# A change to a kernel

A Trainium2 kernel in Tile. Each change is traced through the code before it is run; then its result is given, and at the end why.

## The inputs

From the reference program:

~~~python
kernel_name = 'mk_conv_preact_d4_conv_nchw64_d9e0af'
~~~

The reference program's inputs, by name, type and shape:

~~~text
x: float32 [16, 64, 128, 128]
L0_conv_conv_w: float32 [64, 64]
L2_conv_W: float32 [64, 64, 3, 3]
L2_conv_b: float32 [64]
L3_conv_w_bin: float32 [64, 64, 3, 3]
L3_conv_w1x1: float32 [64, 64, 1, 1]
L3_conv_b1x1: float32 [64]
L3_conv_gamma: float32 [64]
L3_conv_beta: float32 [64]
~~~

## The kernel

This version passes the check below. Parts that the changes do not touch are left out, as marked.

~~~python
from collections import deque
from contextlib import ExitStack
import numpy as np
import concourse.bass as bass
import concourse.tile as tile
from concourse import mybir
from concourse._compat import with_exitstack
F32 = mybir.dt.float32
AF = mybir.ActivationFunctionType
ALU = mybir.AluOpType
AX = mybir.AxisListType
B, C, H, W = 16, 64, 128, 128
P = 128
HW = H * W
HH = H // 2
NP = H // 2
R = 8
NS = HH // R
EARLY = 3
CP = 4
GN_EPS = 1e-5
BN_EPS = 1e-5
TO_SLOTS = [(0, 0, 1, 0), (0, 1, 0, 0), (0, 1, 1, 1), (1, 0, 0, 1), (1, 0, 1, 2), (1, 1, 0, 2)]
TO_PAIRS = [(0, 0, 0, 1), (0, 0, 1, 0), (0, 1, 0, 0), (1, 0, 1, 2), (1, 1, 0, 2), (1, 1, 1, 1)]
PLANE = NP * W
def single(table, n):
    for o in range(2):
        planes = [i for m, i, half, _ in table if (m, half) == (n, o)]
        if len(planes) == 1:
            return o, planes[0]
NAMES = [("I", P), ("same", P), ("all", P), ("gavg", P), ("gmean", P), ("bnavg", P), ("Id", C), ("q", 1),
         ("keep0", 1), ("keep1", 1), ("left", 1), ("right", 1), ("I3", 3 * P), ("lower", 1), ("upper", 1), ("half", 2)]
AT = {}
K_END = 0
# ... lines 35 to 38 left out
    def __init__(self, tc, engine):
        self.tc, self.engine = tc, engine
    def __getattr__(self, name):
        call = getattr(self.engine, name)
        def ordered(*args, **kwargs):
            return self.tc.keep_in_program_order(call(*args, **kwargs))
        return ordered
# ... lines 46 to 49 left out
    def put(name, a):
        k[:, AT[name][0]:AT[name][1]] = a
    same = ch[:, None] == ch[None, :]
# ... lines 53 to 72 left out
def tile_kernel(ctx: ExitStack, tc: tile.TileContext, x, cw_h, w2_t, b2, wbin_t, w1_t, b1, gamma, beta, consts, out):
    nc = tc.nc
    pe, dve, act, sp, pool = (InOrder(tc, e) for e in (nc.tensor, nc.vector, nc.scalar, nc.sync, nc.gpsimd))
    PSUM = bass.MemoryType.PSUM
    cpool = ctx.enter_context(tc.tile_pool(name="cpool", bufs=1))
    dram = ctx.enter_context(tc.tile_pool(name="dram", bufs=1, space=bass.MemoryType.DRAM))
    small = ctx.enter_context(tc.tile_pool(name="small", bufs=4))
    kc = cpool.tile([P, K_END], F32, name="kc")
    def k(name):
        return kc[:, AT[name][0]:AT[name][1]]
    def const(shape, name):
        return cpool.tile(shape, F32, name=name)
    cwh = const([P, C], "cwh")
    b2_sb, b1_sb, gamma_sb, beta_sb = (const([P, 1], n) for n in ("b2_sb", "b1_sb", "gamma_sb", "beta_sb"))
    bn_sum = cpool.tile([P, B * NS], F32, name="bn_sum")
    bn_sq = cpool.tile([P, B * NS], F32, name="bn_sq")
    x2_d = [dram.tile([W + (2 * C + 1) * PLANE], F32, name=f"x2_d{b}") for b in range(B)]
    x3_d = [dram.tile([C * HW], F32, name=f"x3_d{b}") for b in range(B)]
    y_d = [dram.tile([C * HW], F32, name=f"y_d{b}") for b in range(B)]
    def flat(ap):
        return ap.rearrange("p j w -> p (j w)")
    def halves(d, h, r0, n):
        v = d[0:C * HW].rearrange("(c r) -> c r", r=HW)
        return v[:, (h * HH + r0) * W:(h * HH + r0 + n) * W]
    def pairs(d, s):
        return d.rearrange("(c j s w) -> c j s w", j=NP, s=2, w=W)[:, :, s, :]
    def planes(d, shift=0):
        return d[W + shift:W + shift + 2 * C * PLANE].rearrange("(p j w) -> p j w", j=NP, w=W)
    wpool = ctx.enter_context(tc.tile_pool(name="wpool", bufs=1))
    xin = ctx.enter_context(tc.tile_pool(name="xin", bufs=2))
    work = ctx.enter_context(tc.tile_pool(name="work", bufs=2))
    ring = ctx.enter_context(tc.tile_pool(name="ring", bufs=2))
    stp = ctx.enter_context(tc.tile_pool(name="stp", bufs=2))
    ps_two = ctx.enter_context(tc.tile_pool(name="ps_two", bufs=2, space=PSUM))
    ps_one = ctx.enter_context(tc.tile_pool(name="ps_one", bufs=1, space=PSUM))
    ps_po = ctx.enter_context(tc.tile_pool(name="ps_po", bufs=1, space=PSUM))
    ps_g = ctx.enter_context(tc.tile_pool(name="ps_g", bufs=1, space=PSUM))
    ps_sm = ctx.enter_context(tc.tile_pool(name="ps_sm", bufs=1, space=PSUM))
    def sv(name, n=1):
        return small.tile([P, n], F32, tag=name, name=name)
    def cols(o):
        return slice(o * C, (o + 1) * C)
    last = [1]
    def small_product(dst, wt, src):
        for o in (1 - last[0], last[0]):
            pe.matmul(dst[cols(o)], wt[:, cols(o)], src, start=True, stop=True)
        last[0] = o
    bank = ps_sm.tile([P, 512], F32, name="bank")
    turn = [0]
    def sm(n, rows=P):
        if n > 8:
            return bank[0:rows, P:P + n]
        turn[0] = (turn[0] + 1) % 16
        return bank[0:rows, 8 * turn[0]:8 * turn[0] + n]
    xw = wpool.tile([P, W // 2, C + 1, 2], F32, name="xw")
    pool.memset(xw[:, :, C, :], 1.0)
    wb = ring.tile([P, (R + 1) * W + 2], F32, tag="v2", name="wb", bufs=3)
    wb = wb[0:C, 0:9 * C].rearrange("p (y x c) -> p y x c", y=3, x=3)
    w1 = ring.tile([P, R + 2, W], F32, tag="v3", name="w1")[0:C, 0, 0:C]
    sp.dma_start(kc[:, 0:P], consts[:, 0:P])
    pool.dma_start(kc[:, P:K_END], consts[:, P:K_END])
    for t, src in ((wb, wbin_t), (w1, w1_t), (cwh, cw_h)):
        pool.dma_start(t, src)
    junk = wpool.tile([P, R * W], mybir.dt.bfloat16, name="junk")
    wbd = wpool.tile([P, P], F32, name="wbd")
    pool.memset(wbd, 0.0)
    w2 = wpool.tile([P, 3, 3, P], F32, name="w2")
    w3 = wpool.tile([P, 3, 3, P], F32, name="w3")
    pool.memset(w3, 0.0)
    xh = wpool.tile([P, 3, R + 2, W + 2], F32, name="xh")
    pool.memset(xh, 0.0)
    pool.memset(w2, 0.0)
    for t, src in ((b2_sb, b2), (b1_sb, b1), (gamma_sb, gamma), (beta_sb, beta)):
        pool.dma_start(t, src)
    for slot, i, o, ky in TO_SLOTS:
        pool.dma_start(w2[i * C:(i + 1) * C, slot, :, o * C:(o + 1) * C], w2_t[:, ky])
    w0 = wpool.tile([P, P], F32, name="w0")
    pool.memset(w0, 0.0)
    diffs, twins = {}, {}
    for name in ("d2", "d3"):
        diffs[name] = wpool.tile([P, 2, CP, W + 2], F32, name=name)
        pool.memset(diffs[name], 0.0)
        twins[name] = wpool.tile([P, 2, CP, W + 2], F32, name=f"q{name}")
        pool.memset(twins[name], 0.0)
    def weights_of_layer_3(ky):
        pw = bank[C:P, 512 - 3 * C:512].rearrange("p (k c) -> p k c", k=3)
        for kx in range(3):
            pe.matmul(pw[:, kx, :], wb[:, ky, kx, :], w1, start=True, stop=True)
        for slot, i, o, kk in TO_PAIRS:
            if kk == ky:
                act.copy(w3[i * C:(i + 1) * C, slot, :, o * C:(o + 1) * C], pw)
    wm = wpool.tile([P, 3, P], F32, name="wm")
    packed = {}
    def other_weights():
        for n in range(2):
            o = 1 - single(TO_SLOTS, n)[0]
            pool.tensor_copy(wm[:, :, cols(o)], w2[:, n, :, cols(o)])
        for name, w, table in (("pk2", w2, TO_SLOTS), ("pk3", w3, TO_PAIRS)):
            dve.tensor_add(w[:, 2], w[:, 0], w[:, 1])
            packed[name] = wpool.tile([P, 2, C], F32, name=name)
            for n in range(2):
                o, i = single(table, n)
                for kx, half in ((1, i), (0, 1 - i)):
                    pool.tensor_copy(
                        packed[name][half * C:(half + 1) * C, n], w[i * C:(i + 1) * C, n, kx, o * C:(o + 1) * C]
                    )
    now = [0]
    chains = []
    turn_of = [0]
    VECTOR, TENSOR = 1, 0
    def when(who):
        while turn_of[0] % 2 != who:
            yield
    def tick():
        turn_of[0] += 1
        for c in list(chains):
            if next(c, chains) is chains:
                chains.remove(c)
    def rstd(mE, r, me, eps=0.0, root=None):
        dve.tensor_copy(me, mE)
        nv, va = sv("nv"), sv("va")
        dve.scalar_tensor_tensor(nv, me[:, 0:1], me[:, 0:1], me[:, 1:2], op0=ALU.mult, op1=ALU.subtract)
        pool.tensor_scalar(va, nv, -1.0, eps, op0=ALU.mult, op1=ALU.add)
        pool.tensor_tensor(r, va, k("half")[:, 0:1], op=ALU.pow)
        if root is not None:
            pool.tensor_tensor(root, va, k("half")[:, 1:2], op=ALU.pow)
        yield
    def coefficients(st, put, back=None):
        s2 = sv("s2", 2)
        dve.tensor_reduce(s2, st, axis=AX.X, op=ALU.add)
# ... lines 203 to 218 left out
    def gram_chain(b, pg):
        gs = stp.tile([P, C + 1], F32, tag="gs", name=f"gs_{b}", bufs=2)
# ... lines 221 to 234 left out
        g = stp.tile([P, C + 1], F32, tag="g", name=f"g_{b}", bufs=1)
# ... lines 236 to 239 left out
        junk0 = stp.tile([P, C], F32, tag="junk0", name=f"junk0_{b}", bufs=1)
# ... lines 241 to 255 left out
        dd = stp.tile([P, 2, C], F32, tag="dd", name=f"dd_{b}", bufs=1)
# ... lines 257 to 264 left out
        t0 = stp.tile([P, C], F32, tag="t0", name=f"t0_{b}", bufs=1)
        dve.scalar_tensor_tensor(t0, pr[:, 0:C], vv[:, 0:1], g[:, 0:C], op0=ALU.mult, op1=ALU.subtract)
        cs = stp.tile([P, 2, C], F32, tag="cs", name=f"cs_{b}", bufs=1)
        for s in range(2):
            dve.scalar_tensor_tensor(cs[:, s, :], pr[:, C:2 * C], vv[:, 1:2], t0, op0=ALU.mult, op1=ALU.subtract)
        rc = stp.tile([P, C], F32, tag="rc", name=f"rc_{b}", bufs=1)
# ... lines 271 to 283 left out
        ad = stp.tile([P, C], F32, tag="ad", name=f"ad_{b}", bufs=1)
        dve.scalar_tensor_tensor(ad, pq, r2, k("Id"), op0=ALU.mult, op1=ALU.add)
        abd = stp.tile([P, P], F32, tag="abd", name=f"abd_{b}", bufs=EARLY + 3)
        dve.tensor_add(abd, wbd, k("I"))
# ... lines 288 to 295 left out
        pp = stp.tile([P, 2, C], F32, tag="pp", name=f"pp_{b}", bufs=1)
# ... lines 297 to 304 left out
        pk = sm(1)
# ... lines 306 to 322 left out
        co = stp.tile([P, 5], F32, tag="co1", name=f"co1_{b}", bufs=EARLY + 3)
# ... lines 324 to 326 left out
        lead[b] = abd, co
    def gram_product(pg, w, first, end):
        s = w % 2
        pe.matmul(
            pg[s * C:(s + 1) * C, :], xw[:, w // 2, 0:C, s], xw[:, w // 2, :, s],
            start=(w < first + 2), stop=(w >= end - 2),
        )
        last[0] = s
    def rows_to_columns(b, m, t):
        act.copy(
            xw[:, :, m * C // 8:(m + 1) * C // 8, :].rearrange("p w c t -> p c w t"),
            t.rearrange("p c (w t) -> p c w t", t=2),
        )
    rows = []
    def first_gram():
        pg = ps_g.tile([P, CP, W], F32, tag="g", name="pg_0")[:, 0, 0:C + 1]
        src = []
# ... lines 344 to 346 left out
        for m in range(NS):
            t = ring.tile([P, 2, CP, W], F32, tag="x3", name=f"x_first_{m}", bufs=NS + 2)
# ... lines 349 to 352 left out
        for m in range(NS + 1):
            if m < NS:
                two = ps_two.tile([P, 2, CP, W], F32, tag="two", name=f"turned_{m}").rearrange("p a j w -> p (a j) w")
# ... lines 356 to 364 left out
        for m in range(NS):
            t = ring.tile([P, C // 8, W], F32, tag="x3", name=f"xr_1_{m}", bufs=NS + 2)
            sp.dma_start(t, x[1].rearrange("c h w -> h c w")[:, m * C // 8:(m + 1) * C // 8, :])
            rows.append(t)
        for link, _ in enumerate(gram_chain(0, pg)):
            if link in (2, 3, 4, 5, 6):
                rows_to_columns(1, link - 2, rows[link - 2])
    class Gram:
        first, last = 2, NS + 2
        def __init__(self, b):
            self.b, self.xr, self.w, self.parts = b, {}, 0, 0
        def at(self, i, q):
            b = self.b
            n = 4 * (i - NS) + q
            self.part({1: 44, 5: 42, 9: 42}.get(n, 0))
            if n == 10:
                chains.append(gram_chain(b, self.pg))
            if i == 2 and q == 0:
                for m in range(3):
                    self.load(m)
            m = {11: 0, 13: 1, 15: 2, 19: 3, 21: 4, 23: 5, 27: 6, 31: 7}.get(4 * i + q)
            if m is not None:
                rows_to_columns(b, m, self.xr.pop(m))
                if m + 3 < NS:
                    self.load(m + 3)
        def part(self, n):
# ... lines 391 to 393 left out
            if self.b <= 2 * EARLY:
                if self.w == 0:
                    self.pg = ps_g.tile([P, CP, W], F32, tag="g", name=f"pg_{self.b}")[:, 0, 0:C + 1]
# ... lines 397 to 404 left out
        def load(self, m):
            t = xin.tile([P, C // 8, W], F32, tag="xr", name=f"xr_{self.b}_{m}", bufs=3)
            sp.dma_start(t, x[self.b].rearrange("c h w -> h c w")[:, m * C // 8:(m + 1) * C // 8, :])
            self.xr[m] = t
# ... lines 409 to 424 left out
    class Front:
        first, last = -3, NS
        def __init__(self, b):
            self.b, self.xs, self.po, self.x2 = b, {}, {}, {}
            self.four = b >= EARLY
            self.st = stp.tile([P, 2, NS], F32, tag="st2", name=f"st2_{b}")
        def chunk(self, i):
            return xh[:, (self.b * NS + i) % 3]
        def normalized(self, dst, src, rows=slice(0, P)):
            act.activation(dst, src, AF.Identity, bias=self.co[rows, 1:2], scale=self.co[rows, 0:1])
        def load(self, i):
            b = self.b
            t = xin.tile([P, R, W], F32, tag="x", name=f"x_{b}_{i}")
            for h in range(2):
                sp.dma_start(flat(t[h * C:(h + 1) * C]), halves(x[b].rearrange("c h w -> (c h w)"), h, i * R, R))
            self.xs[i] = t
        def mix_four(self, i, g):
            pool, tag = ((ps_po, "po"), (ps_g, "g"))[g]
            po = pool.tile([P, CP, W], F32, tag=tag, name=f"po_{self.b}_{i}_{g}")
            t = self.xs[i][:, g * CP:(g + 1) * CP, :]
            for h in range(2):
                beside.append((po[cols(h)], self.abd[cols(h), cols(h)], t[cols(h)], True, True))
            self.po[i, g] = po
        def mix(self, i, g):
            if self.b == 0 and (i, g) in ((0, 1), (1, 0)):
                po = ps_two.tile([P, 2, CP, W], F32, tag="two", name=f"po_0_{i}_{g}")[:, 0]
            else:
                po = ps_po.tile([P, CP, W], F32, tag="po", name=f"po_{self.b}_{i}_{g}")
            small_product(po, self.abd, self.xs[i][:, g * CP:(g + 1) * CP, :])
            self.po[i, g] = po
        def prepare(self, i, g):
            po = self.po[i, g]
            self.normalized(self.chunk(i)[:, 1 + g * CP:1 + (g + 1) * CP, 1:1 + W], po)
            if g == 0 and i > 0:
                self.normalized(self.chunk(i - 1)[:, R + 1, 1:1 + W], po[:, 0, :])
            if g == 1 and i + 1 < NS:
                self.normalized(self.chunk(i + 1)[:, 0, 1:1 + W], po[:, CP - 1, :])
        def at(self, i, q):
            b = self.b
            if q == 0:
                if i == -3:
                    self.xe = xin.tile([P, W], F32, tag="xe", name=f"xe_{b}", bufs=1)
                    sp.dma_start(self.xe[lo], x[b][:, HH, :])
                    sp.dma_start(self.xe[hi], x[b][:, HH - 1, :])
                    sp.dma_start(x2_d[b][0:W].rearrange("(p w) -> p w", p=1), w0[0:1, 0:W])
                if i + 3 < NS and i + 3 not in self.xs:
                    self.load(i + 3)
                if -1 <= i < NS - 1:
                    self.prepare(i + 1, 1)
                if 1 <= i:
                    self.store(i - 1)
                    act.activation(
                        junk.rearrange("p (j w) -> p j w", w=W), self.x2.pop(i - 1), AF.Square,
                        accum_out=self.st[:, 1, i - 1:i],
                    )
                if i == NS:
                    chains.append(coefficients(self.st, lambda co: coefs2.update({b: co}), b2_sb))
            if q == 1 and -2 <= i < NS - 2:
                if i == -2:
                    self.abd, self.co = lead.pop(b)
                if i == -2 and not self.four:
                    self.pe = ps_g.tile([P, CP, W], F32, tag="g", name=f"pe_{b}")[:, 0, :]
                    small_product(self.pe, self.abd, self.xe)
                if self.four:
                    for g in range(2):
                        self.mix_four(i + 2, g)
                    self.xs.pop(i + 2)
                else:
                    self.mix(i + 2, 0)
            if q == 3 and i == -2 and self.four:
                self.pe = ps_po.tile([P, CP, W], F32, tag="po", name=f"pe_{b}")[:, 0, :]
                small_product(self.pe, self.abd, self.xe)
            if (i, q) == ((-1, 0) if self.four else (-2, 2)):
                nc.gpsimd.memset(self.chunk(0)[lo, 0, :], 0.0)
                self.normalized(self.chunk(0)[hi, 0, 1:1 + W], self.pe[hi], hi)
                self.pel = small.tile([P, W], F32, tag="pel", name=f"pel_{b}", bufs=1)
                self.normalized(self.pel[lo], self.pe[lo], lo)
            if q == 2:
                if i == NS - 2:
                    nc.gpsimd.memset(self.chunk(NS - 1)[hi, R + 1, :], 0.0)
                    act.copy(self.chunk(NS - 1)[lo, R + 1, 1:1 + W], self.pel[lo])
            if 0 <= i < NS:
                self.sobel(i, q)
            if q == 2 and -2 <= i < NS - 2:
                self.prepare(i + 2, 0)
            if q == 3 and -2 <= i < NS - 2 and not self.four:
                self.mix(i + 2, 1)
                self.xs.pop(i + 2)
        def sobel(self, i, q):
            b = self.b
            v = self.chunk(i)
            if q == "first of 0":
                self.u = work.tile([P, R + 1, W + 2], F32, tag="u", name=f"u_{b}_{i}")
                self.e = work.tile([P, R, W + 2], F32, tag="e", name=f"e_{b}_{i}", bufs=1)
# ... lines 519 to 541 left out
        def store(self, i):
            d = planes(x2_d[self.b]).rearrange("(c s) j w -> c s j w", s=2)
            for h in range(2):
                for s in range(2):
                    j0 = (h * HH + i * R) // 2
                    sp.dma_start(
                        d[:, s, j0:j0 + R // 2, :],
                        self.x2[i][h * C:(h + 1) * C].rearrange("p (j s) w -> p s j w", s=2)[:, s],
                    )
    def by_parity(t):
        if isinstance(t, tuple):
            return t
        v = t[:, 0:R, :].rearrange("p (j s) w -> p s j w", s=2)
        return v[:, 0], v[:, 1], t[:, 1:R + 1, :].rearrange("p (j s) w -> p s j w", s=2)[:, 1]
    def difference(name, n, t, m=CP):
        even, odd, after = by_parity(t)
        dve.tensor_sub(diffs[name][:, n, 0:m, 1:1 + W], (after if n else even)[:, 0:m], odd[:, 0:m])
    def taps(o, p, wts, srcs, pad=0):
        made = []
        for kx in (1, 0, 2):
            o0, o1 = (0, W) if kx == 1 else (1, W) if kx == 0 else (0, W - 1)
            for wt, src in zip(wts, srcs):
                made.append((
                    p[cols(o), :, o0:o1], wt[:, kx, cols(o)], src[:, :, o0 + kx - 1 + pad:o1 + kx - 1 + pad]
                ))
        return made
    held = [deque(), deque()]
    def emit(o):
        dst, wt, src, start, stop = held[o].popleft()
        pe.matmul(dst, wt, src, start=start, stop=stop)
        last[0] = o
    sparse, beside = [], []
    def mixing():
        i = now[0] - starts[2][1] - NS * EARLY
        return -2 <= i < NS * (B - EARLY) - 2
    def issue_beside():
        for n in range(0, len(beside), 2):
            for dst, wt, src, start, stop in sparse[n:n + 2] + beside[n:n + 2]:
                pe.matmul(dst, wt, src, start=start, stop=stop)
        for dst, wt, src, start, stop in sparse[len(beside):]:
            pe.matmul(dst, wt, src, start=start, stop=stop)
        last[0] = 1
        sparse.clear()
        beside.clear()
    def issue(halves, before=None, after=None):
        for o in range(2):
            for n, (dst, wt, src) in enumerate(halves[o]):
                held[o].append((dst, wt, src, n == 0 and before != o, n + 1 == len(halves[o]) and after != o))
        while held[0] and held[1]:
            o = 1 - last[0]
            emit(o)
            emit(1 - o)
    def issue_rest():
        while held[0] or held[1]:
            emit(1 - last[0] if held[1 - last[0]] else last[0])
    def products(p, wts, srcs):
        issue([taps(o, p, wts, srcs) for o in range(2)])
    def shared(p, wt, t, m=CP):
        products(p[:, 0:m], [wt], [by_parity(t)[1][:, 0:m]])
    def own(p, n, table, wt, name, m=CP, both=None, apart=None):
        d, q, pk = diffs[name][:, n, 0:m], twins[name][:, n, 0:m], packed[f"pk{name[1]}"][:, n]
        o, _ = single(table, n)
        some = [None, None]
        some[1 - o] = taps(1 - o, p[:, 0:m], [wt[:, n] if both is None else both], [d], 1)
        some[o] = [(p[cols(o), 0:m], pk, q[:, :, 1:1 + W])]
        if not mixing():
            some[o].append((p[cols(o), 0:m, 0:W - 1], wt[:, n, 2, cols(o)], d[:, :, 2:1 + W]))
            issue(some)
        else:
            issue(some, *((o, None) if apart == "before" else (None, o)))
    def last_taps(two, table, wt, name, m=CP, first=False):
        if mixing():
            for n in range(2):
                o, i = single(table, n)
                sparse.append((
                    two[cols(o), n, 0:m], wt[cols(i), n, 2, cols(o)], diffs[name][cols(i), n, 0:m, 2:2 + W],
                    first, not first,
                ))
    tiles3 = {}
    class Layer2:
        first, last = -2, NS
        def __init__(self, b):
            self.b, self.v, self.whole, self.edges, self.p = b, {}, {}, {}, {}
            self.st = stp.tile([P, 2, NS], F32, tag="st3", name=f"st3_{b}")
            tiles3[b] = []
        def load(self, i):
            b = self.b
            N = (R + 1) * W + 2
            t = ring.tile([P, N], F32, tag="v2", name=f"v2_{b}_{i}", bufs=3)
            for c0, c1, shift in ((0, C // 4, 1), (C // 4, C // 2, -1), (C // 2, C, 0)):
                cut = R * W + 1 - shift
                parts = [(0, i * R, N)] if i + 1 < NS else [(0, i * R, cut), (cut, -R, N)]
                for at, j, end in parts:
                    for s in range(2):
                        first = j * W + at - 1 + shift
                        src = x2_d[b][W + first:W + first + 2 * C * PLANE].rearrange("(c s n) -> s c n", s=2, n=PLANE)
                        sp.dma_start(t[s * C + c0:s * C + c1, at:end], src[s, c0:c1, 0:end - at])
            self.v[i] = t[:, 1:N - 1].rearrange("p (j w) -> p j w", w=W)
            self.whole[i] = t
        def store(self, i):
# ... lines 642 to 653 left out
            if i + 1 == NS:
                sp.dma_start(pairs(d, 0)[:, 0:1, :], t[lo, 1, CP - 1:CP])
        def twin(self, n):
            d, q = diffs["d2"], twins["d2"]
            _, i = single(TO_SLOTS, n)
            pool.dma_start(flat(q[cols(i), n]), flat(d[cols(i), n]))
            pool.dma_start(
                flat(q[cols(1 - i), n])[:, 1:CP * (W + 2)], flat(d[cols(i), n])[:, 0:CP * (W + 2) - 1]
            )
        def done(self, co):
            edge = {}
            for half in ("lower", "upper"):
                edge[half] = sv(f"edge_{half}", 2)
                dve.tensor_scalar_mul(edge[half], co, k(half))
            coefs3[self.b] = co, edge
        def square(self, i):
            act.activation(
                junk, tiles3[self.b][i].rearrange("p s j w -> p (s j w)"), AF.Square,
                accum_out=self.st[:, 1, i:i + 1],
            )
        def at(self, i, q):
# ... lines 675 to 677 left out
            if q == 0:
                if i == NS:
                    chains.append(coefficients(self.st, self.done))
                if 1 <= i:
# ... lines 682 to 685 left out
                    x3 = ring.tile([P, 2, CP, W], F32, tag="x3", name=f"x3_{b}_{i - 1}", bufs=NS + 2)
# ... lines 687 to 692 left out
                if 0 <= i < NS:
                    difference("d2", 0, self.v[i], m)
                    self.twin(0)
            if q == 1:
                if i == 0:
                    self.wi = stp.tile([P, 2, 3, P], F32, tag="wi", name=f"wi_{b}", bufs=1)
# ... lines 699 to 703 left out
                if -1 <= i < NS - 1:
# ... lines 705 to 708 left out
                    e = stp.tile([P, 2, R], F32, tag="edges", name=f"edges_{b}_{i + 1}", bufs=3)
# ... lines 710 to 720 left out
                if 0 <= i < NS:
                    self.two = ps_two.tile([P, 2, CP, W], F32, tag="two", name=f"two2_{b}_{i}")
                    last_taps(self.two, TO_SLOTS, w2, "d2", m, True)
            if q == 2:
                if 0 <= i < NS:
                    t = self.v[i]
                    one = ps_one.tile([P, CP, W], F32, tag="one", name=f"one2_{b}_{i}")
                    two = self.two
                    self.p[i] = two, one
                    shared(one, self.wi[:, 0], t, m)
                    if closing:
                        small_product(one[:, m, :], w0, t[:, R, :])
                    both = self.wi[:, 1]
                    own(two[:, 1], 1, TO_SLOTS, w2, "d2", m, both, "before")
                    if closing:
                        p = two[:, 1, m:CP]
                        issue([taps(0, p, [both], [t[:, R:R + 1, :]]), taps(1, p, [both], [t[:, R - 1:R, :]])])
                    self.c = ring.tile([P, CP * W], F32, tag="c2", name=f"c2_{b}_{i}", bufs=1)
                    act.activation(self.c, flat(one), AF.Identity, bias=self.co[:, 5:6])
                if 1 <= i < NS:
                    self.square(i - 1)
                if 1 <= i:
                    self.store(i - 1)
            if q == 3:
                if 0 <= i < NS:
                    t = self.v.pop(i)
                    two, one = self.p[i]
                    both = self.wi[:, 1]
                    own(two[:, 0], 0, TO_SLOTS, w2, "d2", m, both, "before")
                    if closing:
                        p, srcs = two[:, 0, m:CP], [t[:, R - 2:R - 1, :], t[:, R - 1:R, :]]
                        issue([taps(0, p, [w2[:, 0], both], srcs), taps(1, p, [both, w2[:, 1]], srcs)])
            if q == "last of 0" and i == NS:
                self.square(i - 1)
            if q == "last of 3" and -1 <= i < NS - 1:
                difference("d2", 1, self.v[i + 1], CP if i + 2 < NS else CP - 1)
                self.twin(1)
    class Layer3:
        first, last = -1, NS
        def __init__(self, b):
            self.b, self.v, self.p, self.y = b, {}, {}, {}
        def prepare(self, i):
            b, tiles = self.b, tiles3[self.b]
            t = ring.tile([P, R + 2, W], F32, tag="v3", name=f"v3_{b}_{i}")
            self.v[i] = t[:, CP:2 * CP], t[:, 0:CP], t[:, CP + 1:R + 1]
            def norm(dst, src, co):
                act.activation(dst, src, AF.Identity, bias=co[:, 1:2], scale=co[:, 0:1])
            if i == 0:
# ... lines 769 to 779 left out
        def twin(self, n):
            d, q = diffs["d3"], twins["d3"]
            _, i = single(TO_PAIRS, n)
            act.copy(q[cols(i), n, :, 1:1 + W], d[cols(i), n, :, 1:1 + W])
            act.copy(q[cols(1 - i), n, :, 2:2 + W], d[cols(i), n, :, 1:1 + W])
        def at(self, i, q):
            b = self.b
            n = b * NS + i
            if q == 0 and 0 <= i < NS:
                self.twin(1)
                t = self.v[i]
                one = ps_one.tile([P, CP, W], F32, tag="one", name=f"one3_{b}_{i}")
                two = ps_two.tile([P, 2, CP, W], F32, tag="two", name=f"two3_{b}_{i}")
                self.p[i] = two, one
                shared(one, w3[:, 2], t)
                own(two[:, 0], 0, TO_PAIRS, w3, "d3")
            if q == 1:
                if 0 <= i < NS:
                    two, one = self.p[i]
                    own(two[:, 1], 1, TO_PAIRS, w3, "d3")
                    last_taps(two, TO_PAIRS, w3, "d3")
                    self.v.pop(i)
                    self.c = ring.tile([P, CP * W], F32, tag="c3", name=f"c3_{b}_{i}", bufs=1)
                    act.activation(self.c, flat(one), AF.Identity, bias=b1_sb)
                if i + 1 < NS:
                    self.prepare(i + 1)
                if 1 <= i:
                    y = self.y.pop(i - 1)
                    for s in range(2):
                        for z in range(2):
                            v = pairs(y_d[b], s)[:, (i - 1) * R:i * R, :].rearrange("c (n z) w -> c z n w", z=2)
                            sp.dma_start(v[:, z], y[s * C:(s + 1) * C, z])
            if q == 2:
                if 0 <= i < NS:
                    y = ring.tile([P, 2, CP, W], F32, tag="y", name=f"y_{b}_{i}")
                    self.y[i] = y
                    two = self.p.pop(i)[0].rearrange("p s j w -> p s (j w)")
                    dve.scalar_tensor_tensor(
                        y.rearrange("p s j w -> p s (j w)"), two, 1.0,
                        self.c.unsqueeze(1).to_broadcast([P, 2, CP * W]),
                        op0=ALU.mult, op1=ALU.add, accum_out=bn_sum[:, n:n + 1],
                    )
                if i + 1 < NS:
                    difference("d3", 0, self.v[i + 1])
            if q == 3:
                if i + 1 < NS:
                    self.twin(0)
                    difference("d3", 1, self.v[i + 1])
                if 0 <= i < NS:
                    act.activation(
                        junk, self.y[i].rearrange("p s j w -> p (s j w)"), AF.Square,
                        accum_out=bn_sq[:, n:n + 1],
                    )
    starts = ((Layer3, 35), (Layer2, 25), (Front, 15))
    live = {}
    def run(stage, b, i, q):
        if 0 <= b < B and stage.first <= i <= stage.last:
            if (stage, b) not in live:
                live[stage, b] = stage(b)
            live[stage, b].at(i, q)
    first_gram()
    pace = {}
    at = 12
# ... lines 843 to 847 left out
    N = R * W
    parts = [(b, q) for b in range(B) for q in range(C * HW // P // N)]
    room, loaded = deque(), deque()
    def whole(d, q):
        return d.rearrange("(p n) -> p n", p=P)[:, q * N:(q + 1) * N]
    def rest(pool, tag, shape, bufs, n=None):
        for m in range(bufs if n is None else n):
            t = pool.tile([P] + shape, F32, tag=tag, name=f"end_{tag}_{len(room)}", bufs=bufs)
            while len(t.shape) > 2:
                t = t.rearrange("p a b c -> p (a b) c" if len(t.shape) == 4 else "p a b -> p (a b)")
            room.append(t[:, 0:N])
    def slices(t, n):
        room.extend(t[:, j * N:(j + 1) * N] for j in range(n))
    fetched = [0]
    def fetch():
        n = fetched[0]
        if n < len(parts):
            b, q = parts[n]
            yt, rt = room.popleft(), room.popleft()
            sp.dma_start(yt, whole(y_d[b], q))
            sp.dma_start(rt, whole(x3_d[b], q))
            loaded.append((yt, rt))
            fetched[0] += 1
    for step in range(starts[2][1] - 2, steps):
        now[0] = step
        for q in range(4):
# ... lines 874 to 877 left out
            for stage, at in starts:
                if stage is Front and q in (1, 3):
                    issue_rest()
                for b in range(B):
                    run(stage, b, step - at - NS * b, q)
            issue_beside()
            if q in (0, 3):
# ... lines 885 to 900 left out
            if step == last_one - NS and q == 0:
# ... lines 902 to 907 left out
            if step == last_one and q == 0:
                rest(ring, "v2", [(R + 1) * W + 2], 3)
                for t in (diffs["d2"], twins["d2"]):
                    slices(t.rearrange("p n j w -> p (n j w)"), 1)
            if step >= last_one and q == 2:
                n = 3 if step == last_one else 1 if step < last_one + NS - 2 else 0
                rest(ring, "x3", [2, CP, W], NS + 2, n)
# ... lines 915 to 923 left out
    mv = cpool.tile([P, 2], F32, name="mv")
# ... lines 925 to 928 left out
    me = cpool.tile([P, 2], F32, name="me_bn")
    dve.tensor_copy(me, pm)
    var = cpool.tile([P, 1], F32, name="var_bn")
    dve.scalar_tensor_tensor(var, me[:, 0:1], me[:, 0:1], me[:, 1:2], op0=ALU.mult, op1=ALU.subtract)
    dve.tensor_scalar(var, var, -1.0, BN_EPS, op0=ALU.mult, op1=ALU.add)
    sd = cpool.tile([P, 1], F32, name="sd_bn")
    act.activation(sd, var, AF.Sqrt)
    r0 = cpool.tile([P, 1], F32, name="r0_bn")
    dve.reciprocal(r0, sd)
    e = cpool.tile([P, 1], F32, name="e_bn")
    dve.scalar_tensor_tensor(e, var, r0, r0, op0=ALU.mult, op1=ALU.mult)
    dve.tensor_scalar(e, e, -0.5, 1.5, op0=ALU.mult, op1=ALU.add)
    sc = cpool.tile([P, 1], F32, name="sc")
    dve.tensor_mul(sc, r0, e)
    dve.tensor_mul(sc, sc, gamma_sb)
    sh = cpool.tile([P, 1], F32, name="sh")
# ... lines 945 to 954 left out
def kernel(x, L0_conv_conv_w, L2_conv_W, L2_conv_b, L3_conv_w_bin, L3_conv_w1x1, L3_conv_b1x1, L3_conv_gamma,
# ... lines 956 to 958 left out
    def laid(a):
        return np.ascontiguousarray(a)
    def both(a):
        return laid(np.tile(np.asarray(a).reshape(C, -1), (2, 1)))
    def twice(a):
        return laid(np.repeat(np.asarray(a).reshape(C, -1), 2, axis=0))
# ... lines 965 to 977 left out
    args = {
        n: nc.dram_tensor(f"in_{n}", a.shape, mybir.dt.from_np(a.dtype), kind="ExternalInput").ap()
        for n, a in given.items()
    }
    out = nc.dram_tensor("out_0", (B, C, H, W), F32, kind="ExternalOutput").ap()
# ... lines 983 to 987 left out
~~~

## The check

Each version is built for the chip and then run in the instruction-level simulator with its race detector on. The run must end, and the outputs must be finite and agree with the reference within bounds. A version can fail by a data race, a semaphore race, a deadlock, NaN or inf, wrong values, a read of memory that it has not written, or a refusal by the build. The simulator fills memory that was never written with NaN and refuses most reads of bytes that still belong to an earlier tile. Tile gives a tile its slot at its first write; tiles of one tag take their slots in the order in which the code first writes them, while other ready work may be reordered; a deadlock over slots is found when the kernel is built.

## Change 1, to the kernel above

~~~diff
--- before.py
+++ after.py
@@ -148,12 +148,16 @@
         pool.dma_start(w2[i * C:(i + 1) * C, slot, :, o * C:(o + 1) * C], w2_t[:, ky])
     w0 = wpool.tile([P, P], F32, name="w0")
     pool.memset(w0, 0.0)
-    diffs, twins = {}, {}
-    for name in ("d2", "d3"):
-        diffs[name] = wpool.tile([P, 2, CP, W + 2], F32, name=name)
-        pool.memset(diffs[name], 0.0)
-        twins[name] = wpool.tile([P, 2, CP, W + 2], F32, name=f"q{name}")
-        pool.memset(twins[name], 0.0)
+    d2, q2, d3 = [], None, None
+    for name in ("d2a", "d2b", "q2", "d3"):
+        t = wpool.tile([P, 2, CP, W + 2], F32, name=name)
+        pool.memset(t, 0.0)
+        if name in ("d2a", "d2b"):
+            d2.append(t)
+        elif name == "q2":
+            q2 = t
+        else:
+            d3 = t
     def weights_of_layer_3(ky):
         pw = bank[C:P, 512 - 3 * C:512].rearrange("p (k c) -> p k c", k=3)
         for kx in range(3):
@@ -163,6 +167,7 @@
                 act.copy(w3[i * C:(i + 1) * C, slot, :, o * C:(o + 1) * C], pw)
     wm = wpool.tile([P, 3, P], F32, name="wm")
     packed = {}
+    cross = wpool.tile([P, 2, C], F32, name="cross")
     def other_weights():
         for n in range(2):
             o = 1 - single(TO_SLOTS, n)[0]
@@ -176,6 +181,10 @@
                     pool.tensor_copy(
                         packed[name][half * C:(half + 1) * C, n], w[i * C:(i + 1) * C, n, kx, o * C:(o + 1) * C]
                     )
+        for n in range(2):
+            o, i = single(TO_SLOTS, n)
+            for kx in (1, 2):
+                pool.tensor_copy(cross[cols(1 - i), kx - 1], w2[cols(i), n, kx, cols(o)])
     now = [0]
     chains = []
     turn_of = [0]
@@ -443,7 +452,7 @@
             po = pool.tile([P, CP, W], F32, tag=tag, name=f"po_{self.b}_{i}_{g}")
             t = self.xs[i][:, g * CP:(g + 1) * CP, :]
             for h in range(2):
-                beside.append((po[cols(h)], self.abd[cols(h), cols(h)], t[cols(h)], True, True))
+                across.append((po[cols(h)], self.abd[cols(h), cols(h)], t[cols(h)], True, True))
             self.po[i, g] = po
         def mix(self, i, g):
             if self.b == 0 and (i, g) in ((0, 1), (1, 0)):
@@ -553,9 +562,11 @@
             return t
         v = t[:, 0:R, :].rearrange("p (j s) w -> p s j w", s=2)
         return v[:, 0], v[:, 1], t[:, 1:R + 1, :].rearrange("p (j s) w -> p s j w", s=2)[:, 1]
-    def difference(name, n, t, m=CP):
-        even, odd, after = by_parity(t)
-        dve.tensor_sub(diffs[name][:, n, 0:m, 1:1 + W], (after if n else even)[:, 0:m], odd[:, 0:m])
+    def spread(rows, step):
+        ap = list(rows.ap)
+        return bass.AP(tensor=rows.tensor, offset=rows.offset, ap=[ap[0], [step, 2]] + ap[1:])
+    def difference(d, even, odd, m=CP):
+        dve.tensor_sub(d[:, :, 0:m, 1:1 + W], even[:, :, 0:m], odd.unsqueeze(1).to_broadcast([P, 2, CP, W])[:, :, 0:m])
     def taps(o, p, wts, srcs, pad=0):
         made = []
         for kx in (1, 0, 2):
@@ -570,23 +581,23 @@
         dst, wt, src, start, stop = held[o].popleft()
         pe.matmul(dst, wt, src, start=start, stop=stop)
         last[0] = o
-    sparse, beside = [], []
+    def both_layers(step):
+        return starts[0][1] <= step < starts[1][1] + NS * B
     def mixing():
         i = now[0] - starts[2][1] - NS * EARLY
         return -2 <= i < NS * (B - EARLY) - 2
-    def issue_beside():
-        for n in range(0, len(beside), 2):
-            for dst, wt, src, start, stop in sparse[n:n + 2] + beside[n:n + 2]:
-                pe.matmul(dst, wt, src, start=start, stop=stop)
-        for dst, wt, src, start, stop in sparse[len(beside):]:
-            pe.matmul(dst, wt, src, start=start, stop=stop)
-        last[0] = 1
-        sparse.clear()
-        beside.clear()
-    def issue(halves, before=None, after=None):
+    straight, across = [], []
+    def section():
+        while straight or across:
+            for side in (straight, across):
+                for dst, wt, src, start, stop in side[0:2]:
+                    pe.matmul(dst, wt, src, start=start, stop=stop)
+                    last[0] = 1
+                del side[0:2]
+    def issue(halves):
         for o in range(2):
             for n, (dst, wt, src) in enumerate(halves[o]):
-                held[o].append((dst, wt, src, n == 0 and before != o, n + 1 == len(halves[o]) and after != o))
+                held[o].append((dst, wt, src, n == 0, n + 1 == len(halves[o])))
         while held[0] and held[1]:
             o = 1 - last[0]
             emit(o)
@@ -598,24 +609,33 @@
         issue([taps(o, p, wts, srcs) for o in range(2)])
     def shared(p, wt, t, m=CP):
         products(p[:, 0:m], [wt], [by_parity(t)[1][:, 0:m]])
-    def own(p, n, table, wt, name, m=CP, both=None, apart=None):
-        d, q, pk = diffs[name][:, n, 0:m], twins[name][:, n, 0:m], packed[f"pk{name[1]}"][:, n]
+    def own(p, n, table, wt, d, pk, q=None, m=CP, both=None):
+        d = d[:, n, 0:m]
         o, _ = single(table, n)
-        some = [None, None]
+        some = [[], []]
         some[1 - o] = taps(1 - o, p[:, 0:m], [wt[:, n] if both is None else both], [d], 1)
-        some[o] = [(p[cols(o), 0:m], pk, q[:, :, 1:1 + W])]
-        if not mixing():
-            some[o].append((p[cols(o), 0:m, 0:W - 1], wt[:, n, 2, cols(o)], d[:, :, 2:1 + W]))
-            issue(some)
-        else:
-            issue(some, *((o, None) if apart == "before" else (None, o)))
-    def last_taps(two, table, wt, name, m=CP, first=False):
-        if mixing():
+        if q is not None:
+            some[o] = [
+                (p[cols(o), 0:m], pk[:, n], q[:, n, 0:m, 1:1 + W]),
+                (p[cols(o), 0:m, 0:W - 1], wt[:, n, 2, cols(o)], d[:, :, 2:1 + W]),
+            ]
+        issue(some)
+    def apart(two, table, wt, d, kxs, first, end, m=CP):
+        for kx in kxs:
             for n in range(2):
                 o, i = single(table, n)
-                sparse.append((
-                    two[cols(o), n, 0:m], wt[cols(i), n, 2, cols(o)], diffs[name][cols(i), n, 0:m, 2:2 + W],
-                    first, not first,
+                straight.append((
+                    two[cols(o), n, 0:m], wt[cols(i), n, kx, cols(o)], d[cols(i), n, 0:m, kx:kx + W],
+                    kx == first, kx == end,
+                ))
+    def apart_across(two, table, q, kxs, first, end, m=CP):
+        for kx in kxs:
+            for n in range(2):
+                o, i = single(table, n)
+                w = W - 1 if kx == 2 else W
+                wt = cross[cols(1 - i), kx - 1] if kx else packed["pk2"][cols(1 - i), n]
+                across.append((
+                    two[cols(o), n, 0:m, 0:w], wt, q[cols(1 - i), n, 0:m, kx + 1:kx + 1 + w], kx == first, kx == end,
                 ))
     tiles3 = {}
     class Layer2:
@@ -653,13 +673,17 @@
                 sp.dma_start(v, t[lo, s, 0:m])
             if i + 1 == NS:
                 sp.dma_start(pairs(d, 0)[:, 0:1, :], t[lo, 1, CP - 1:CP])
-        def twin(self, n):
-            d, q = diffs["d2"], twins["d2"]
-            _, i = single(TO_SLOTS, n)
-            pool.dma_start(flat(q[cols(i), n]), flat(d[cols(i), n]))
-            pool.dma_start(
-                flat(q[cols(1 - i), n])[:, 1:CP * (W + 2)], flat(d[cols(i), n])[:, 0:CP * (W + 2) - 1]
-            )
+        def different(self, i):
+            d, t = d2[i % 2], self.v[i]
+            even, odd, _ = by_parity(t)
+            difference(d, spread(even, 2 * W), odd, CP if i + 1 < NS else CP - 1)
+            for n in range(2):
+                _, k = single(TO_SLOTS, n)
+                if not both_layers(now[0] + 1):
+                    pool.dma_start(flat(q2[cols(k), n]), flat(d[cols(k), n]))
+                pool.dma_start(
+                    flat(q2[cols(1 - k), n])[:, 1:CP * (W + 2)], flat(d[cols(k), n])[:, 0:CP * (W + 2) - 1]
+                )
         def done(self, co):
             edge = {}
             for half in ("lower", "upper"):
@@ -690,9 +714,6 @@
                         self.c.unsqueeze(1).to_broadcast([P, 2, CP * W]),
                         op0=ALU.mult, op1=ALU.add, accum_out=self.st[:, 0, i - 1:i],
                     )
-                if 0 <= i < NS:
-                    difference("d2", 0, self.v[i], m)
-                    self.twin(0)
             if q == 1:
                 if i == 0:
                     self.wi = stp.tile([P, 2, 3, P], F32, tag="wi", name=f"wi_{b}", bufs=1)
@@ -720,7 +741,12 @@
                     self.load(i + 2)
                 if 0 <= i < NS:
                     self.two = ps_two.tile([P, 2, CP, W], F32, tag="two", name=f"two2_{b}_{i}")
-                    last_taps(self.two, TO_SLOTS, w2, "d2", m, True)
+                    if both_layers(now[0]):
+                        if mixing():
+                            apart_across(self.two, TO_SLOTS, q2, (0, 1), 0, None, m)
+                            apart(self.two, TO_SLOTS, w2, d2[i % 2], (2,), None, 2, m)
+                        else:
+                            apart_across(self.two, TO_SLOTS, q2, (0, 1, 2), 0, 2, m)
             if q == 2:
                 if 0 <= i < NS:
                     t = self.v[i]
@@ -730,11 +756,6 @@
                     shared(one, self.wi[:, 0], t, m)
                     if closing:
                         small_product(one[:, m, :], w0, t[:, R, :])
-                    both = self.wi[:, 1]
-                    own(two[:, 1], 1, TO_SLOTS, w2, "d2", m, both, "before")
-                    if closing:
-                        p = two[:, 1, m:CP]
-                        issue([taps(0, p, [both], [t[:, R:R + 1, :]]), taps(1, p, [both], [t[:, R - 1:R, :]])])
                     self.c = ring.tile([P, CP * W], F32, tag="c2", name=f"c2_{b}_{i}", bufs=1)
                     act.activation(self.c, flat(one), AF.Identity, bias=self.co[:, 5:6])
                 if 1 <= i < NS:
@@ -746,15 +767,20 @@
                     t = self.v.pop(i)
                     two, one = self.p[i]
                     both = self.wi[:, 1]
-                    own(two[:, 0], 0, TO_SLOTS, w2, "d2", m, both, "before")
+                    for n in range(2):
+                        own(
+                            two[:, n], n, TO_SLOTS, w2, d2[i % 2], packed["pk2"],
+                            None if both_layers(now[0]) else q2, m, both,
+                        )
                     if closing:
+                        p = two[:, 1, m:CP]
+                        issue([taps(0, p, [both], [t[:, R:R + 1, :]]), taps(1, p, [both], [t[:, R - 1:R, :]])])
                         p, srcs = two[:, 0, m:CP], [t[:, R - 2:R - 1, :], t[:, R - 1:R, :]]
                         issue([taps(0, p, [w2[:, 0], both], srcs), taps(1, p, [both, w2[:, 1]], srcs)])
             if q == "last of 0" and i == NS:
                 self.square(i - 1)
             if q == "last of 3" and -1 <= i < NS - 1:
-                difference("d2", 1, self.v[i + 1], CP if i + 2 < NS else CP - 1)
-                self.twin(1)
+                self.different(i + 1)
     class Layer3:
         first, last = -1, NS
         def __init__(self, b):
@@ -777,27 +803,31 @@
                 norm(t[:, 0:CP, :], tiles[i][:, 0], self.co)
                 norm(t[:, CP + 1:R, :], tiles[i][:, 1, 0:CP - 1], self.co)
                 norm(t[:, R, :], tiles[i][:, 1, CP - 1, :], self.edge["upper"])
-        def twin(self, n):
-            d, q = diffs["d3"], twins["d3"]
-            _, i = single(TO_PAIRS, n)
-            act.copy(q[cols(i), n, :, 1:1 + W], d[cols(i), n, :, 1:1 + W])
-            act.copy(q[cols(1 - i), n, :, 2:2 + W], d[cols(i), n, :, 1:1 + W])
+        def twin(self):
+            for n in range(2):
+                _, i = single(TO_PAIRS, n)
+                act.copy(d2[0][cols(i), n, :, 1:1 + W], d3[cols(i), n, :, 1:1 + W])
+                act.copy(d2[0][cols(1 - i), n, :, 2:2 + W], d3[cols(i), n, :, 1:1 + W])
         def at(self, i, q):
             b = self.b
             n = b * NS + i
             if q == 0 and 0 <= i < NS:
-                self.twin(1)
                 t = self.v[i]
                 one = ps_one.tile([P, CP, W], F32, tag="one", name=f"one3_{b}_{i}")
                 two = ps_two.tile([P, 2, CP, W], F32, tag="two", name=f"two3_{b}_{i}")
                 self.p[i] = two, one
                 shared(one, w3[:, 2], t)
-                own(two[:, 0], 0, TO_PAIRS, w3, "d3")
+                if not both_layers(now[0]):
+                    own(two[:, 0], 0, TO_PAIRS, w3, d3, packed["pk3"], d2[0])
             if q == 1:
                 if 0 <= i < NS:
                     two, one = self.p[i]
-                    own(two[:, 1], 1, TO_PAIRS, w3, "d3")
-                    last_taps(two, TO_PAIRS, w3, "d3")
+                    if both_layers(now[0]):
+                        for k in range(2):
+                            own(two[:, k], k, TO_PAIRS, w3, d3, None)
+                        apart(two, TO_PAIRS, w3, d3, range(3), 0, 2)
+                    else:
+                        own(two[:, 1], 1, TO_PAIRS, w3, d3, packed["pk3"], d2[0])
                     self.v.pop(i)
                     self.c = ring.tile([P, CP * W], F32, tag="c3", name=f"c3_{b}_{i}", bufs=1)
                     act.activation(self.c, flat(one), AF.Identity, bias=b1_sb)
@@ -820,11 +850,11 @@
                         op0=ALU.mult, op1=ALU.add, accum_out=bn_sum[:, n:n + 1],
                     )
                 if i + 1 < NS:
-                    difference("d3", 0, self.v[i + 1])
+                    even, odd, _ = self.v[i + 1]
+                    difference(d3, spread(even, W), odd)
             if q == 3:
-                if i + 1 < NS:
-                    self.twin(0)
-                    difference("d3", 1, self.v[i + 1])
+                if i + 1 < NS and not both_layers(now[0] + 1):
+                    self.twin()
                 if 0 <= i < NS:
                     act.activation(
                         junk, self.y[i].rearrange("p s j w -> p (s j w)"), AF.Square,
@@ -880,7 +910,7 @@
                     issue_rest()
                 for b in range(B):
                     run(stage, b, step - at - NS * b, q)
-            issue_beside()
+            section()
             if q in (0, 3):
                 for b in range(B):
                     run(Layer2, b, step - starts[1][1] - NS * b, f"last of {q}")
@@ -898,6 +928,8 @@
             if q == 1 and step == first + 5:
                 other_weights()
             tick()
+            if step == starts[1][1] + NS * B - 1 and q == 0:
+                pool.memset(d2[0], 0.0)
             if step == last_one - NS and q == 0:
                 slices(xw.rearrange("p w c t -> p (w c t)"), 8)
                 slices(xh.rearrange("p a j w -> p (a j w)"), 3)
@@ -907,7 +939,7 @@
                 rest(work, "e", [R, W + 2], 1)
             if step == last_one and q == 0:
                 rest(ring, "v2", [(R + 1) * W + 2], 3)
-                for t in (diffs["d2"], twins["d2"]):
+                for t in (d2[1], q2):
                     slices(t.rearrange("p n j w -> p (n j w)"), 1)
             if step >= last_one and q == 2:
                 n = 3 if step == last_one else 1 if step < last_one + NS - 2 else 0
~~~

### Trace

1. Hunks in order.
- `diffs`/`twins` become `d2[0]`, `d2[1]`, `q2`, `d3`, each `[P, 2, 4, 130]`, memset to zero.
- New `cross` `[P, 2, C]`, filled in `other_weights` from `w2`.
- `mix_four` appends to `across`.
- `spread` builds an access pattern by hand; `difference` writes both `n` in one `tensor_sub`.
- `both_layers`, `straight`, `across`, `section`; `issue` loses `before`/`after`.
- `own` takes `d`, `pk`, `q`; `apart` and `apart_across` queue 64-row matmuls into tag `two`.
- `Layer2.different` replaces `twin`; the n=1 `own` call and its closing move to q=3, beside those of n=0.
- `Layer3.twin` writes `d2[0]`; the `d3` difference is whole at q=2.
- Main loop: `section()`, a memset of `d2[0]`, end slices of `d2[1]` and `q2`.

2. Indices. `single` gives (o,i) = (0,1) for n=0 and (1,0) for n=1 in `TO_SLOTS`; (1,0) and (0,1) in `TO_PAIRS`. Layer2 computes in steps 25..152, Layer3 in 35..162. `both_layers` is 35..152, their overlap. `mixing` is 37..140, which equals Front b=3, i=-2 (15+24-2) to b=15, i=5 (15+120+5), inside the overlap.

3. `spread`. Layer2: `even` is rows 0,2,4,6; step `2 * W` gives rows 2,4,6,8, the old `after`. The last element is 1+8W+W-1 = 9W = 1152, below N = 1154. Layer3: `even` is rows 4..7; step W gives rows 5..8 = `t[:, CP + 1:R + 1]`, of 10 rows. The Trainium skill ("SBUF — State Buffer") says later dims step along the partition; both steps stay inside the row and dim 0 is kept. Three free dims, both inputs start at partition 0. The n=0 difference of Layer2 now reads `v[i]` one quarter-step earlier, beside the n=1 difference; it adds row 0. The printed writer is `load(i + 2)`, at q=1 a step before. The left-out lines of `Layer2.at` are not judged.

4. Values of the single halves. The DMA makes `q2[1-i][c] = d[i][c-1]`. In `apart_across`, kx=0 reads q 1..128 = d 0..127 with `pk2[cols(1 - i), n]`, which `other_weights` fills from kx=0. kx=1 reads q 2..129 = d 1..128 with `cross[.., 0]`. kx=2 reads q 3..129 = d 2..128 into output columns 0..126 with `cross[.., 1]`. These match `taps` with pad 1. `cross[cols(1 - i)]` is half 0 for n=0 and half 1 for n=1, so no entry is overwritten. It is written with `packed`, which step 25 already needs; its first read is step 35. `apart` reads `d[kx:kx + W]`; columns 0 and 129 of `d3` keep their zero, since `difference` writes 1..128 only.

5. Order and flags in `section`, step 40. Layer3 runs first, so `straight` = L3 kx0, kx1, kx2, then L2 kx2 (pairs n=0,1). `across` = L2 kx0, kx1, then mix g0, g1. Rounds: (L3 kx0, L2 kx0), (L3 kx1, L2 kx1), (L3 kx2, mix g0), (L2 kx2, mix g1). L2's start comes in round 1, its stop in round 4. At steps 35, 36 and 141..152 both lists hold six entries, kx0 starts over the full width and kx2 in `across` adds on 127 columns. The Trainium skill ("PSUM — Partial Sum Buffer") says a start clears bits over bank × written quadrants: `own` starts on `cols(1 - o)`, the singles on `cols(o)`, so neither clears the other. The closings at i=7 start on row 3 after the groups of their half: those from `own` by the `held[o]` queue order, those from `section` because it runs at q=1.

6. Do two row tiles meet in one bank × quadrant? In mixing steps `two[cols(0), 0]` is written from rows 0..63 (L2 kx1, round 2) and from rows 64..127 (L2 kx2, round 4). The same page warns that such writes collide when they overlap, and Tile gives two matmuls queue order only. Between them stand four matmuls plus the n=1 partner. One is mix g0, h=0: rows 0..63, columns 0..63, the very array tile of L2 kx1 n=0, streaming 512 columns with other weights. Another is L3 kx2 n=1, on the tile that L2 kx2 n=0 uses. The Trainium skill ("TensorE: Matmul & The Clock Gate") states that matmuls start and end in program order and that a weight load overlaps only on another row group or the background buffer. So round 3 fills all four tiles between the two writes, and no overlap follows from the printed order. n=1 is the mirror case. No semaphore stands there, so this remains the weakest closure.

7. Deferred matmuls against their readers. With `q=None`, `own` k=0 and k=1 put three taps in opposite queues, and the second `issue` drains both. At q=0 and q=2 `held` is empty, so `shared` emits 3+3 before `act.activation(self.c, flat(one), ...)`. Layer3 alone: q=0 leaves one entry, q=1 makes 3 and 3. `issue_rest()` at q=3 runs after Layer2 and before "last of 3", so all reads of `q2` and `d2[i % 2]` are traced before `different(i + 1)`. `section()` at q=1 precedes the `d3` write at q=2.

8. Lifetimes. `different(i + 1)` writes `d2[(i+1) % 2]`; i=7 reads `d2[1]` while the next sample's i=-1 writes `d2[0]`. `q2[cols(k)]` is copied at steps 24..33 and read at 25..34; `apart_across` reads only `cols(1 - i)`. With m=3 the DMA also moves row 3, which holds older finite data. `d2[0]` is last read by Layer2 at step 151 (i=6). The memset is at 25+128-1 = 152, q=0. The first `twin` is at step 152, q=3, since `both_layers(153)` is false; at step 34 `both_layers(35)` suppresses it. Layer2 at step 152 uses `d2[1]`. `twin` writes columns 2..129 of half 1-i, and column 1 is zero through the memset. The end slices take 1024 of 1040 elements and leave `d2[0]` alone; `last_one` is defined in left-out lines, and the `v2` ring is given up on the same line.

9. Slots of tag `two`, bufs 2. At step s the first writes are `two3` (`own`, q=1), then `two2` (`section`). The earlier `two3` was read at q=2 of s-1 and the earlier `two2` at q=0 of s, both traced before. Tag `one` alternates q=0/q=1 and q=2. No cycle arises. The local `k` in `different` and `Layer3.at` shadows `k()` only in bodies that never call it. SBUF grows by 512 bytes per partition for `cross`; the total cannot be formed from the printed lines.

10. Weighing. No fault is certain. The possible ones, in the order met: a refusal at build over the 512 bytes or the hand-built pattern; then a bank conflict from step 37 on, L2 kx2 against L2 kx1 in `two[cols(o), n]`. That is the riskiest new access, and `for side in (straight, across)` with `side[0:2]` closes it by placing round 3 between the two writes. The forecast is a pass.

Verdict before the run: it passes the check (chance of passing: 66 in 100).

### Result

The version failed with a data race.

~~~text
PsumBankConflict: PSUM bank conflict (core 0): PE WRITE(two2_1_4_3351) and the earlier PE WRITE(two2_1_4_3351) both use PSUM bank 2, partitions 0-31, and nothing orders them: the earlier instruction is PE instruction #1456 and engine PE is only synchronized with PE instructions through #1435. PSUM collision: two Tensor Engine matmuls from different row tiles (stationary operands at SBUF partitions 0 and 64, tiling mode 64x64) write the same PSUM bank quadrant (partitions 0-63 and 0-63) without ordering. The PE array runs different row tiles of one tiling mode concurrently; on trn2 this is NRT error 1004 (PSUM_COLLISION) at 4 or more fp32 columns per matmul and silently wrong sums at 1-2 columns.
Prior Instruction I-3364 :  PE Matmult out=[dt.float32@two2_1_4_3351_set:[[1024, 64], [1, 512]]] in=[dt.float32@q2_184_set+2:[[1040, 64], [130, 4], [1, 128]], dt.float32@cross_189_set:[[128, 64], [1, 64]]] start_tensor_calc=False stop_tensor_calc=False tile_size=(64, 64) tile_position=(0, 0) 
Current Instruction I-3370 :  PE Matmult out=[dt.float32@two2_1_4_3351_set:[[1024, 64], [1, 512]]] in=[dt.float32@d2a_180_set+66562:[[1040, 64], [130, 4], [1, 128]], dt.float32@w2_162_set+73984:[[1152, 64], [1, 64]]] start_tensor_calc=False stop_tensor_calc=True tile_size=(64, 64) tile_position=(64, 0) 
~~~

## Trying a fix

Step 6 found this pair and dismissed it. `two2_1_4` belongs to step 37, the first mixing step: I-3364 is kx1 from `q2` and `cross` on row tile 0, I-3370 kx2 from `d2a` on row tile 64. PE #1456 precedes, with synchronization only through #1435. All three taps need one row tile.

~~~diff
--- before.py
+++ after.py
@@ -743,9 +743,5 @@
                     self.two = ps_two.tile([P, 2, CP, W], F32, tag="two", name=f"two2_{b}_{i}")
                     if both_layers(now[0]):
-                        if mixing():
-                            apart_across(self.two, TO_SLOTS, q2, (0, 1), 0, None, m)
-                            apart(self.two, TO_SLOTS, w2, d2[i % 2], (2,), None, 2, m)
-                        else:
-                            apart_across(self.two, TO_SLOTS, q2, (0, 1, 2), 0, 2, m)
+                        apart_across(self.two, TO_SLOTS, q2, (0, 1, 2), 0, 2, m)
             if q == 2:
                 if 0 <= i < NS:
~~~

Each `two[cols(o), n]` of Layer2 now takes its 64-row taps from one row tile, the form that steps 35 and 36 already ran. In mixing steps `across` holds ten entries and `straight` six, so the last two rounds of `section` carry only the mix, into banks of its own. No tile or byte is added. The remaining risk is a later fault that step 37 hid, such as the handover of `d2[0]` at step 152. Chance of passing: 83 in 100.

The patched version passed the check.

The pass confirms that no mixed row tiles remain on `two[cols(o), n]` in the printed taps; a chip was not tried. It is a cure, with no wait added. "All three taps need one row tile" is too strong: a semaphore wait between the writes would also order them. Given up is the kx2 pairing: eight and eight entries become six and ten. `def mixing()` keeps no printed caller.

## Why change 1 failed

The rule that decides the case stands in the message and in the PSUM page that the trace cites: software must synchronize writes by different row tiles of one tiling mode to one bank × quadrant. Queue order and five matmuls in between are no such synchronization.

Before the change `last_taps` gave each `two[cols(o), n]` one 64-row write in a mixing step and none in other steps, and its other writers used all 128 rows.

An overlap of the two writes is error 1004 on a chip. Whether the matmuls in between prevent it there was not run.

The trace in hindsight. Step 6 found the exact pair and closed it wrongly: "So round 3 fills all four tiles between the two writes, and no overlap follows from the printed order." It took matmuls in between for synchronization. Starting and ending in program order does not mean that an earlier matmul ends before a later one starts; the TensorE page that the step cites shows row tiles running side by side, with starts about 4 ns apart. The background weight buffer, which the step itself mentions, also weakens the argument from a reused tile.

The step admitted "No semaphore stands there", and that was the finding: the only engine calls in `section` are `pe.matmul`. Step 10 named step 37 correctly but repeated the false closure, "closes it by placing round 3 between the two writes". The round order of step 5 holds. The patched version passed with `section` unchanged, once the taps of one group shared a row tile.

To carry over. When a change writes PSUM with matmuls that use only some of the 128 rows, in one accumulation group or in several, list the start partition of the stationary operand for every write to each bank × quadrant. If two differ within one tiling mode and no wait or explicit drain between them covers the completion of the earlier one, count it as a conflict; other matmuls issued in between are neither.
